# A change to a kernel

A Trainium2 kernel in raw Bass. Each change is traced through the code before it is run; then its result is given, and at the end why.

## The inputs

The reference program's inputs, by name, type and shape:

~~~text
x: float32 [8, 512, 256]
condB_tauraws: float32 [8]
cond_256: float32 [8, 64]
condB_bn2: float32 [8]
cond_1024: float32 [8, 256]
itok_B_0_2: int32 [8]
L0_cond_tau_ctx: float32 []
L0_cond_Wg: float32 [256, 512]
L0_cond_bg: float32 [256]
L0_cond_Wn1: float32 [64, 256]
L0_cond_bn1: float32 [64]
L0_cond_Wsoma: float32 [256, 256]
L0_cond_bsoma: float32 [256]
L0_cond_Wtemp: float32 [256, 256]
L0_cond_btemp: float32 [256]
L0_cond_Wout: float32 [256, 256]
L0_cond_gamma: float32 [256]
L0_cond_beta: float32 [256]
L1_cond_expert_wi: float32 [4, 256, 1024]
L1_cond_expert_wo: float32 [4, 1024, 256]
L1_cond_share_wi: float32 [3, 256, 1024]
L1_cond_share_wo: float32 [3, 1024, 256]
L1_cond_gate_vecs: float32 [3, 4]
L1_cond_gate_w1: float32 [1024, 256]
L1_cond_gate_w2: float32 [256, 4]
~~~

## The kernel

This version passes the check below. Parts that the changes do not touch are left out, as marked.

~~~python
from contextlib import ExitStack
import numpy as np
import concourse.bass as bass
from concourse import mybir
ALU = mybir.AluOpType
ACT = mybir.ActivationFunctionType
F32 = mybir.dt.float32
F32R = mybir.dt.float32r
I32 = mybir.dt.int32
AX_X = mybir.AxisListType.X
P = 128
B, T, E = 8, 512, 256
CT = E // P
# ... lines 14 to 17 left out
NS = 3
TYPES = 3
FFNS = NS + 2
UF = F // 2
# ... lines 22 to 25 left out
LAG = 2
NU = 4
TT = T // P
# ... lines 29 to 31 left out
W_PARTS = (slice(0, W_GATE), slice(W_GATE, W_SOMA), slice(W_SOMA, W_ALL))
(C_BG, C_BSOMA, C_BTEMP, C_GAMMA, C_BETA, C_BN1, C_BN2, C_BLEND, C_TAU, C_GV, C_ALL) = np.cumsum(
    [0, CT, CT, CT, CT, CT, 1, 1, CT * D, D + 1, TYPES * NE]).tolist()
PLAN_TENSOR = {
    0.5: ["mod_hidden"], 1.5: ["soma"], 2.5: ["mod", "gate_hidden"], 4.5: ["wgate"],
    24.5: ["tgate"], 27.5: ["out"], 31.5: ["turn"],
# ... lines 38 to 51 stand in the diff
    PLAN_VECTOR[8.5 + 2 * _d] = [f"ema_out{_d}"]
PLAN_SYNC = {
    3: ["mod"], 4: ["modb0", "modb1"], 8: ["store"], 10: ["modb2"], 14: ["modb3"], 33: ["next_x"],
}
PLANS = {"sync": PLAN_SYNC, "tensor": PLAN_TENSOR, "scalar": PLAN_SCALAR, "vector": PLAN_VECTOR, "gpsimd": {}}
def from_slot(plan, first, head):
    return {**head, **{k: names for k, names in plan.items() if k >= first}}
FIRST_PLANS = {
    "sync": from_slot(PLAN_SYNC, 8, {5: ["mod"], 6: ["modb0", "modb1"]}),
    "tensor": from_slot(PLAN_TENSOR, 8, {2.5: ["mod_hidden"], 3.5: ["soma"], 4.5: ["mod"], 5.5: ["wgate"]}),
    "scalar": from_slot(PLAN_SCALAR, 8, {0.5: ["x_hi"], 1.5: ["ctx_hi"], 3: ["mod_hidden"], 4: ["soma"], 5: ["mod"],
                                         6: ["wgate"]}),
    "vector": from_slot(PLAN_VECTOR, 7.5, {0.5: ["ctx_scan", "x_lo"], 2: ["ctx_lo"], 3.5: ["mod_hidden_lo"],
# ... lines 65 to 77 stand in the diff
def later(count):
    return not isinstance(count, int) or count > 0
def final(f):
    return isinstance(f, int) and f == B - 1
class Period:
    def __init__(self, n, f, n_parity, f_parity, aux_before, plans=PLANS):
        self.n, self.f, self.n_parity, self.f_parity, self.plans = n, f, n_parity, f_parity, plans
        orders = ([], [])
# ... lines 86 to 89 left out
        self.aux = [{name: aux_before[m] + i for i, name in enumerate(order)} for m, order in enumerate(orders)]
# ... lines 91 to 94 left out
def build(nc, x, w_ctx, params, types_row, types_all, shared_wi, shared_wo, expert_wi, expert_wo,
          gate_w1, gate_w2, out):
    mod_scratch = nc.dram_tensor("mod_scratch", [D, T], F32, kind="Internal").ap()
    with ExitStack() as ctx:
        def sb(name, shape, dt=F32):
            return ctx.enter_context(nc.sbuf_tensor(name, shape, dt))
        def sem(name):
            return ctx.enter_context(nc.semaphore(name))
# ... lines 103 to 106 left out
        wi_hi = sb("wi_hi", [P, 2, CT * UF], F32R)
        wi_lo = sb("wi_lo", [P, 2, CT * UF], F32R)
        wo_hi = sb("wo_hi", [P, 2, UT * E], F32R)
        wo_lo = sb("wo_lo", [P, 2, UT * E], F32R)
        hid_hi = sb("hid_hi", [P, NU, T], F32R)
        hid_lo = sb("hid_lo", [P, NU, T], F32R)
# ... lines 113 to 116 left out
        types_sb = sb("types_sb", [1, B], I32)
        types_b = sb("types_b", [P, B], I32)
        types_f = sb("types_f", [P, B])
        y = sb("y", [P, 5, CT, T])
        x2 = sb("x2", [P, 2, CT, T])
        x2_hi = sb("x2_hi", [P, 2, CT, T], F32R)
        x2_lo = sb("x2_lo", [P, 2, CT, T], F32R)
# ... lines 124 to 138 left out
        normed = sb("normed", [P, TT, E])
        ident = sb("ident", [P, P])
# ... lines 141 to 146 left out
        wab = sb("wab", [P, 2, B])
        picks = sb("picks", [P, TYPES, B])
# ... lines 149 to 165 left out
        ps_up = [ctx.enter_context(nc.psum_tensor(f"ps_up{i}", [P, T], F32)) for i in range(NU)]
        ps_down = [ctx.enter_context(nc.psum_tensor(f"ps_down{i}", [P, T], F32)) for i in range(CT)]
        ps_aux = [ctx.enter_context(nc.psum_tensor(f"ps_aux{i}", [P, T], F32)) for i in range(2)]
        par_loaded = sem("par_loaded")
# ... lines 170 to 185 left out
        up_done = sem("up_done")
# ... lines 187 to 189 left out
        y_ready = sem("y_ready")
        experts_ready = sem("experts_ready")
# ... lines 192 to 229 left out
        gate_sig = sem("gate_sig")
        gate_soft = sem("gate_soft")
        mixed = sem("mixed")
        wa_ready = sem("wa_ready")
        out_stored = sem("out_stored")
# ... lines 235 to 240 stand in the diff
        open_modh = sem("open_modh")
        open_mod = sem("open_mod")
        open_modded = sem("open_modded")
        open_wgate = sem("open_wgate")
        open_wsig = sem("open_wsig")
# ... lines 246 to 263 left out
        open_stats = sem("open_stats")
        open_meanvar = sem("open_meanvar")
        open_std = sem("open_std")
        open_rstd = sem("open_rstd")
        open_normed = sem("open_normed")
# ... lines 269 to 274 stand in the diff
            return 4 if i == 1 and parity else i
        raw_wc = y[:, :, :, :].rearrange("p i c t -> p (i c t)")
        open_modulation = y[:, 1:5, :, :]
# ... lines 278 to 283 stand in the diff
            return par[:, c + i:c + i + 1]
        def drive(eng, mixture, beside):
            ctx_uses, gating_uses = (6, 6), (1, 0)
            both_uses = [ctx_uses[m] + gating_uses[m] for m in range(2)]
            def alone(p, slots):
# ... lines 289 to 291 left out
            def run(b, parity, p, last):
                for k in range(SLOTS):
                    for s in p.steps(eng, k):
                        beside(s, k, p)
                    mixture(b, k, parity, last)
# ... lines 297 to 299 left out
            pairs_of_batches = (B - 2) // 2
# ... lines 301 to 306 left out
            before = [ctx_uses[m] + (B - 2) * both_uses[m] for m in range(2)]
            after = [before[m] + gating_uses[m] for m in range(2)]
            run(B - 1, 1, Period(None, B - 2, None, 0, before), True)
            yield "mixture ends"
            alone(Period(None, B - 1, None, 1, after), range(SLOTS))
# ... lines 312 to 319 left out
        def _(sp):
            expert = {}
            def load_wi(b, u):
                b, u, count, buf = unit_of(b, u)
                if later(count - 1):
                    sp.wait_ge(wi_ready, count - 1)
                sp.dma_start(raw_wi[:, buf, :], source(shared_wi, expert_wi, b, u)).then_inc(wi_loaded[buf], 16)
            def load_wo(b, u):
                b, u, count, buf = unit_of(b, u)
                if later(count - 1):
                    sp.wait_ge(wo_ready, count - 1)
                sp.dma_start(raw_wo[:, buf, :], source(shared_wo, expert_wo, b, u)).then_inc(wo_loaded[buf], 16)
            def source(shared, experts, b, u):
                ffn, half = u // 2, u % 2
                if ffn < NS:
                    return shared[ffn, half]
                if (ffn, half) == (NS, 0) and shared is shared_wi:
                    at = b if isinstance(b, int) else bass.ds(b, 1)
                    cell = types_sb[0:1, b:b + 1] if isinstance(b, int) else types_sb[0:1, at]
                    expert["now"] = sp.value_load(cell, min_val=0, max_val=TYPES - 1)
                e = expert["now"] + (ffn - NS)
                return experts[bass.ds(e, 1), half].rearrange("o p f -> (o p) f")
            def load_x(m):
                if later(m * 2):
                    sp.wait_ge(x2_ready, m * 2)
                row = x[m] if isinstance(m, int) else x[bass.ds(m, 1)].rearrange("o p f -> (o p) f")
                sp.dma_start(xt[:, :, :].rearrange("p c t -> p (c t)"), row).then_inc(x_loaded, 16)
            def mixture(b, k, parity, last):
# ... lines 348 to 352 left out
            def beside(step, k, p):
# ... lines 354 to 356 left out
                elif step == "mod":
                    sp.wait_ge(mod_ready, n + 1)
                    sp.dma_start(mod_scratch, mod[:, :]).then_inc(mod_stored, 16)
                elif step.startswith("modb"):
                    q = int(step[-1])
                    if q == 0:
                        sp.wait_ge(mod_stored, n * 16 + 16)
                    if q >= 2:
                        sp.wait_ge(ema_in, (n - 1) * (2 * D) + 4 * (q - 1))
                    sp.dma_start(modb[:, q % 2, :, :], mod_scratch[2 * q:2 * q + 2, :].partition_broadcast(P))\
# ... lines 367 to 373 stand in the diff
                    row = out[f] if isinstance(f, int) else out[bass.ds(f, 1)].rearrange("o p f -> (o p) f")
                    sp.dma_start(row, x2[:, p.f_parity, :, :].rearrange("p c t -> p (c t)")).then_inc(out_stored, 16)
            sp.dma_start(par[:, :], params).then_inc(par_loaded, 16)
            load_x(0)
            for i, part in enumerate(W_PARTS):
                sp.dma_start(raw_wc[:, part], w_ctx[0][:, part]).then_inc(wc_loaded[i], 16)
            sp.dma_start(ident[:, :], w_ctx[1][:, 0:P]).then_inc(ident_loaded, 16)
            sp.dma_start(types_sb[:, :], types_row).then_inc(types_loaded, 16)
            sp.dma_start(types_b[:, :], types_all).then_inc(types_loaded, 16)
# ... lines 383 to 385 left out
            sp.wait_ge(mod_ready, 1)
            sp.dma_start(mod_scratch, mod[:, :]).then_inc(mod_stored, 16)
            sp.wait_ge(mod_stored, 16)
            for i in range(len(W_PARTS)):
                sp.wait_ge(wc_ready[i], 1)
            for q in range(OPEN_SPREAD // 2, D // 2):
                sp.dma_start(open_modulation[:, q, :, :], mod_scratch[2 * q:2 * q + 2, :].partition_broadcast(P))\
                    .then_inc(open_modb[q], 16)
            load_wo(0, 1)
            sp.wait_ge(open_sum, (D - 1) * CT)
            sp.dma_start(gw1[:, :, :].rearrange("p k e -> p (k e)"), gate_w1).then_inc(gw1_loaded, 16)
            sp.dma_start(gw2[:, :, :].rearrange("p k e -> p (k e)"), gate_w2).then_inc(gw2_loaded, 16)
            sp.wait_ge(types_loaded, 32)
# ... lines 399 to 401 left out
            for _ in drive("sync", mixture, beside):
                pass
            sp.wait_ge(out_stored, (B - 1) * 16)
            for c in range(CT):
                sp.wait_ge(last_stored[c], 16)
        @block.tensor
        def _(pe):
            def product(ps, w_hi, w_lo, x_hi, x_lo, start, stop):
# ... lines 410 to 427 stand in the diff
                if j == 0:
                    pe.wait_ge(wo_ready, b * UNITS + (u + 1))
                pe.wait_ge(hid_ready, b * SLOTS + (k + 1))
                for c in range(CT):
                    at = slice(j * E + c * P, j * E + (c + 1) * P)
                    if k % TPF == 0 and ffn == 0 and later(b * 2):
                        pe.wait_ge(experts_ready, b * 2 - (1 - c))
                    if k % TPF == 0 and ffn > 0:
                        pe.wait_ge(y_ready, b * 8 + (2 * ffn - 1 + c))
                    mm = product(ps_down[c][:, :], wo_hi[:, u % 2, at], wo_lo[:, u % 2, at], hid_hi[:, k % NU, :],
                                 hid_lo[:, k % NU, :], k % TPF == 0, k % TPF == TPF - 1)
                mm.then_inc(down_done, 1)
            def mixture(b, k, parity, last):
                if k + LAG < SLOTS:
                    up(b, k + LAG, parity)
                elif not last:
                    up(b + 1, k + LAG - SLOTS, 1 - parity)
                down(b, k)
            def modulation(ps):
                at = slice(W_N2, W_N2 + P)
                pe.matmul(ps, wc_hi[:, at], modh_hi[:, :], start=True, stop=False)
                return pe.matmul(ps, wc_hi[0:H1, at], modh_lo[0:H1, :], start=False, stop=True)
            def project(p, stage, terms):
                for m in range(CT):
                    if later(p.aux[m][stage]):
                        pe.wait_ge(aux_free[m], p.aux[m][stage])
                    for i, (w, xh, xl) in enumerate(terms):
                        at = slice(w + m * P, w + (m + 1) * P)
                        mm = product(ps_aux[m][:, :], wc_hi[:, at], wc_lo[:, at], xh, xl, i == 0, i == len(terms) - 1)
                    mm.then_inc(aux_ready[m], 1)
            def beside(step, k, p):
# ... lines 459 to 463 left out
                elif step == "mod_hidden":
# ... lines 465 to 467 left out
                    for c in range(CT):
                        at = slice(W_N1 + c * P, W_N1 + (c + 1) * P)
                        mm = product(ps_aux[0][:, :], wc_hi[:, at], wc_lo[:, at], xg_hi[:, c, :], xg_lo[:, c, :],
                                     c == 0, c == CT - 1)
                    mm.then_inc(aux_ready[0], 1)
                elif step == "mod":
# ... lines 474 to 476 left out
                    modulation(ps_aux[1][:, :]).then_inc(aux_ready[1], 1)
# ... lines 478 to 480 left out
                elif step == "tgate":
                    pe.wait_ge(temp_split, n)
                    project(p, "tgate", c_terms(W_TEMP))
                elif step == "out":
                    pe.wait_ge(sg_split, n)
                    for t in range(TT):
# ... lines 487 to 490 left out
                        for c in range(CT):
                            tok = slice(t * P, (t + 1) * P)
                            at = slice(W_OUT + c * E, W_OUT + (c + 1) * E)
                            mm = product(ps_aux[bank][:, (t % 2) * E:(t % 2 + 1) * E], xg_hi[:, c, tok],
                                         xg_lo[:, c, tok], wc_hi[:, at], wc_lo[:, at], c == 0, c == CT - 1)
                        if t % 2 == 1:
                            mm.then_inc(aux_ready[bank], 1)
                elif step == "turn":
                    pe.wait_ge(normed_ready, n)
                    for c in range(CT):
                        if later(p.aux[c]["turn"]):
                            pe.wait_ge(aux_free[c], p.aux[c]["turn"])
                        for t in range(TT):
                            mm = pe.transpose(ps_aux[c][:, t * P:(t + 1) * P], normed[:, t, c * P:(c + 1) * P], ident[:, :])
                        mm.then_inc(aux_ready[c], 1)
                elif step == "gate_hidden":
# ... lines 507 to 509 left out
                    pe.matmul(ps_aux[0][:, 0:E], ones[:, :], gpart[:, :], start=True, stop=True).then_inc(aux_ready[0], 1)
            def context(ps, w, xh, xl, start, stop, m=0):
                at = slice(w + m * P, w + (m + 1) * P)
                return product(ps, wc_hi[:, at], wc_lo[:, at], xh, xl, start, stop)
            def fill(place, bank=ps_down[0]):
                for _ in range(FILLERS[place]):
                    pe.matmul(bank[:, 0:P], ones[:, :], ones[:, :], start=True, stop=True)
            def opening():
                pe.wait_ge(consts_ready, 1)
                fill("x")
                pe.wait_ge(wc_ready[0], 1)
                pe.wait_ge(x_ready, 1)
                for c in range(CT):
                    mm = context(ps_up[0][:, :], W_N1 + c * P, xg_hi[:, c, :], xg_lo[:, c, :], c == 0, c == CT - 1)
                mm.then_inc(open_hidden, 1)
                pe.wait_ge(wc_ready[1], 1)
                for m in range(CT):
                    for c in range(CT):
                        context(ps_aux[m][:, :], W_GATE + c * E, xg_hi[:, c, :], xg_lo[:, c, :], c == 0, False, m)
                pe.wait_ge(modh_split, 1)
                modulation(ps_up[1][:, :]).then_inc(open_mod, 1)
                pe.wait_ge(ctx_split, 1)
                for m in range(CT):
                    for c in range(CT):
                        mm = context(ps_aux[m][:, :], W_GATE + (CT + c) * E, ct_hi[:, c, :], ct_lo[:, c, :], False,
                                     c == CT - 1, m)
                    mm.then_inc(open_wgate, 1)
                pe.wait_ge(open_select, OPEN_SPREAD)
                pe.wait_ge(mod_ready, 1)
                for d in range(OPEN_SPREAD):
                    pe.matmul(ps_up[d][:, :], select[:, d, :], mod[:, :], start=True, stop=True).then_inc(open_spread, 1)
                pe.wait_ge(wc_ready[2], 1)
                for m in range(CT):
                    for c in range(CT):
                        mm = context(ps_up[2 + m][:, :], W_SOMA + c * E, xg_hi[:, c, :], xg_lo[:, c, :], c == 0,
                                     c == CT - 1, m)
                    mm.then_inc(open_soma, 1)
                for d in range(D - 1):
                    for c in range(CT):
                        at = d * CT + c
                        pe.wait_ge(open_diag, at + 1)
                        pe.wait_ge(open_trace, at + 1)
                        pe.matmul(ps_down[c][:, :], diag[:, at * P:(at + 1) * P],
                                  open_traces[d % len(open_traces)][:, c, :], start=(d == 0), stop=(d == D - 2))\
                            .then_inc(open_sum, 1)
                for m in range(CT):
                    for c in range(CT):
                        pe.wait_ge(open_temp_split, c + 1)
                        mm = context(ps_aux[m][:, :], W_TEMP + c * E, ct_hi[:, c, :], ct_lo[:, c, :], c == 0,
                                     c == CT - 1, m)
                    mm.then_inc(open_tgate, 1)
                fill("out")
                for h in range(2):
                    pe.wait_ge(open_sg_split, 3 + h)
                    for t in range(2):
                        for c in range(CT):
                            tok = slice((2 * h + t) * P, (2 * h + t + 1) * P)
                            at = slice(W_OUT + c * E, W_OUT + (c + 1) * E)
                            mm = product(ps_up[h][:, t * E:(t + 1) * E], xg_hi[:, c, tok], xg_lo[:, c, tok],
                                         wc_hi[:, at], wc_lo[:, at], c == 0, c == CT - 1)
                    mm.then_inc(open_out, 1)
                pe.wait_ge(ident_loaded, 16)
                for h in range(2):
                    fill(f"normed{h}")
                    pe.wait_ge(open_normed, h + 1)
                    for c in range(CT):
                        for t in range(2):
                            mm = pe.transpose(ps_up[2 + h][:, c * HALF + t * P:c * HALF + (t + 1) * P],
                                              normed[:, 2 * h + t, c * P:(c + 1) * P], ident[:, :])
# ... lines 579 to 592 stand in the diff
                return act.activation(out_ap, in_ap, ACT.Copy)
            def both(t):
                return t[:, :, :].rearrange("p c t -> p (c t)")
            def wi_round(b, u):
                b, u, count, buf = unit_of(b, u)
                act.wait_ge(wi_loaded[buf], b * (UNITS // 2 * 16) + 16 * (u // 2 + 1))
                if later(count * UT - UT):
                    act.wait_ge(up_done, count * UT - UT)
                hi(wi_hi[:, buf, :], raw_wi[:, buf, :]).then_inc(wi_hi_ready, 1)
# ... lines 602 to 607 left out
            def relu(b, k):
                act.wait_ge(up_done, b * SLOTS + (k + 1))
                if later(b * SLOTS + (k + 1 - NU)):
                    act.wait_ge(down_done, b * SLOTS + (k + 1 - NU))
                act.activation(hid_hi[:, k % NU, :], ps_up[k % NU][:, :], ACT.Relu).then_inc(hid_hi_ready, 1)
            def read_out(b, ffn, parity):
                act.wait_ge(down_done, b * SLOTS + (ffn + 1) * TPF)
                if later(b * 8):
                    act.wait_ge(mixed, (b - 1) * 8 + (2 * ffn + 2 if ffn else 0))
                if ffn == NS:
                    act.wait_ge(wa_ready, b + 1)
                for c in range(CT):
                    scale = wa_now[:, 0:1] if ffn == NS else 1.0
                    act.activation(y[:, y_at((ffn + 1) % (NS + 1), parity), c, :], ps_down[c][:, :], ACT.Copy, scale=scale)\
                        .then_inc(y_ready, 1)
            def mixture(b, k, parity, last):
                if k % TPF == 0 and k > 0:
                    read_out(b, k // TPF - 1, parity)
                if k + LAG < SLOTS:
                    relu(b, k + LAG)
                elif not last:
                    relu(b + 1, k + LAG - SLOTS)
# ... lines 630 to 634 left out
            def beside(step, k, p):
                n, f = p.n, p.f
                if step in ("x_hi", "next_x_hi"):
                    m = n + (step == "next_x_hi")
                    act.wait_ge(x_loaded, m * 16 + 16)
                    hi(both(xg_hi), both(xt)).then_inc(x_hi_ready, 1)
                elif step in ("ctx_hi", "next_ctx_hi"):
                    m = n + (step == "next_ctx_hi")
                    act.wait_ge(ctx_ready, m * 2 + 2)
                    hi(both(ct_hi), both(ctxt)).then_inc(ctx_hi_ready, 1)
                elif step == "soma":
                    for c in range(CT):
                        act.wait_ge(aux_ready[c], p.aux[c]["soma"] + 1)
                        act.activation(soma[:, c, :], ps_aux[c][:, :], ACT.Gelu, bias=col(C_BSOMA, c))\
                            .then_inc(aux_free[c], 1)
                elif step == "mod_hidden":
                    act.wait_ge(aux_ready[0], p.aux[0]["mod_hidden"] + 1)
                    act.activation(modh[:, :], ps_aux[0][:, :], ACT.Gelu, bias=col(C_BN1)).then_inc(aux_free[0], 1)
                    act.wait_ge(aux_free[0], p.aux[0]["mod_hidden"] + 1)
                    hi(modh_hi[:, :], modh[:, :]).then_inc(modh_hi_ready, 1)
                elif step == "mod":
                    act.wait_ge(aux_ready[1], p.aux[1]["mod"] + 1)
                    act.activation(mod[:, :], ps_aux[1][0:D, :], ACT.Sigmoid, bias=par[0:D, C_BN2:C_BN2 + 1])\
# ... lines 658 to 660 left out
                elif step in ("wgate", "tgate"):
                    bias = {"wgate": C_BG, "tgate": C_BTEMP}[step]
                    for c in range(CT):
                        act.wait_ge(aux_ready[c], p.aux[c][step] + 1)
                        act.activation(gates[:, c, :], ps_aux[c][:, :], ACT.Sigmoid, bias=col(bias, c))\
# ... lines 666 to 675 left out
                elif step == "turn":
                    if later((n - 1) * 16):
                        act.wait_ge(out_stored, (n - 1) * 16)
                    for c in range(CT):
                        act.wait_ge(aux_ready[c], p.aux[c]["turn"] + 1)
                        act.activation(x2[:, p.n_parity, c, :], ps_aux[c][:, :], ACT.Identity, bias=col(C_BETA, c),
                                       scale=col(C_GAMMA, c)).then_inc(aux_free[c], 1)
                elif step == "x2_hi":
                    act.wait_ge(x2_ready, n * 2 + 2)
                    hi(both(x2_hi[:, p.n_parity, :, :]), both(x2[:, p.n_parity, :, :])).then_inc(x2_hi_ready, 1)
# ... lines 686 to 690 left out
            def opening():
                act.wait_ge(par_loaded, 16)
# ... lines 693 to 697 left out
                for t in range(TYPES):
                    act.activation(pairs[:, t, :], par[:, C_GV + t * NE:C_GV + (t + 1) * NE], ACT.Exp,
                                   bias=soft[:, 4 + t:5 + t], scale=10.0, accum_out=soft[:, 7 + t:8 + t])\
# ... lines 701 to 710 left out
                act.activation(modh[:, :], ps_up[0][:, :], ACT.Gelu, bias=col(C_BN1)).then_inc(open_modh, 1)
# ... lines 712 to 716 left out
                act.activation(mod[:, :], ps_up[1][0:D, :], ACT.Sigmoid, bias=par[0:D, C_BN2:C_BN2 + 1])\
                    .then_inc(open_modded, 1)
                act.wait_ge(open_modded, 1)
                act.activation(mod[:, :], mod[:, :], ACT.Copy, bias=0.5).then_inc(mod_ready, 1)
                for c in range(CT):
                    act.wait_ge(open_wgate, c + 1)
                    act.activation(gates[:, c, :], ps_aux[c][:, :], ACT.Sigmoid, bias=col(C_BG, c)).then_inc(open_wsig, 1)
                act.wait_ge(blend_ready, CT)
                act.wait_ge(ident_loaded, 16)
                for d in range(D - 1):
                    for c in range(CT):
                        at = d * CT + c
                        act.activation(diag[:, at * P:(at + 1) * P], ident[:, :], ACT.Copy, scale=blend_w[:, c, d:d + 1])\
                            .then_inc(open_diag, 1)
                for c in range(CT):
                    act.wait_ge(open_soma, c + 1)
                    act.activation(soma[:, c, :], ps_up[2 + c][:, :], ACT.Gelu, bias=col(C_BSOMA, c))
# ... lines 734 to 741 left out
                for c in range(CT):
                    act.activation(x2[:, 0, c, :], xt[:, c, :], ACT.Identity, bias=col(C_BETA, c)).then_inc(open_base, 1)
                for c in range(CT):
                    act.wait_ge(open_tgate, c + 1)
                    for h in range(2):
                        act.activation(gates[:, c, half(h)], ps_aux[c][:, half(h)], ACT.Sigmoid, bias=col(C_BTEMP, c))\
                            .then_inc(open_tsig, 1)
                    for h in range(2):
                        act.wait_ge(open_sg, 2 * c + h + 1)
                        hi(xg_hi[:, c, half(h)], gates[:, c, half(h)]).then_inc(open_sg_hi, 1)
                act.wait_ge(warm, 3)
                fetch_table(ACT.Sqrt)
                def x2_round(h):
                    act.wait_ge(x2_ready, h + 1)
                    hi(x2_hi[:, 0, :, half(h)], x2[:, 0, :, half(h)]).then_inc(open_x2_hi, 1)
# ... lines 757 to 759 left out
                        .then_inc(open_std, 1)
                x2_round(0)
                x2_round(1)
            opening()
            relu(0, 0)
# ... lines 765 to 770 stand in the diff
                return dve.tensor_tensor(out_ap, in_ap, f32(hi_ap), ALU.subtract)
            def both(t):
                return t[:, :, :].rearrange("p c t -> p (c t)")
            def relu_lo(b, k):
# ... lines 775 to 784 stand in the diff
                if later(b * 2):
                    dve.wait_ge(experts_ready, b * 2)
                source = wab[:, :, b] if isinstance(b, int) else wab[:, :, bass.ds(b, 1)].rearrange("p a o -> p (a o)")
                dve.tensor_copy(wa_now[:, :], source).then_inc(wa_ready, 1)
            def shared_gate_part(b, parity):
                dve.wait_ge(y_ready, b * 8 + 6)
                for i, q in enumerate((2, 3, 4, 5, 6, 7)):
                    first = y[:, y_at(q // 2, parity), q % 2, 0:1]
                    if i == 0:
                        last = dve.tensor_scalar(gpart[:, :], gw1[:, q, :], first, None, ALU.mult)
                    else:
                        dve.wait_ge(gate_part, b * 8 + i)
                        last = dve.scalar_tensor_tensor(gpart[:, :], gw1[:, q, :], first, gpart[:, :], ALU.mult, ALU.add)
                    last.then_inc(gate_part, 1)
            def mixture(b, k, parity, last):
                if k == 0 and not (isinstance(b, int) and b == 0):
                    add_expert_b(b - 1, slice(0, T), experts_ready)
                if k + LAG < SLOTS:
                    relu_lo(b, k + LAG)
                elif not last:
                    relu_lo(b + 1, k + LAG - SLOTS)
                if k == 0:
                    pick_weights(b)
                if k == GATE_PART_SLOT:
                    shared_gate_part(b, parity)
            def mix(f, parity, i):
                at = MIX_ORDER.index(i)
                if at == 0:
                    dve.wait_ge(gate_soft, f * 6 + 6)
                for c in range(CT):
                    if at:
                        dve.wait_ge(mixed, f * 8 + (2 * at - 1 + c))
                    dve.scalar_tensor_tensor(x2[:, parity, c, :], y[:, y_at(i, parity), c, :], g[:, i:i + 1], x2[:, parity, c, :],
                                             ALU.mult, ALU.add).then_inc(mixed, 1)
# ... lines 819 to 831 stand in the diff
                    m = n + (step == "next_x_lo")
                    dve.wait_ge(x_hi_ready, m + 1)
                    lo(both(xg_lo), both(xt), both(xg_hi)).then_inc(x_ready, 1)
                elif step in ("ctx_scan", "next_ctx_scan"):
                    m = n + (step == "next_ctx_scan")
                    dve.wait_ge(x_loaded, m * 16 + 16)
                    for c in range(CT):
                        dve.tensor_tensor_scan(ctxt[:, c, :], alpha[:, D:D + 1].broadcast_to([P, T]), xt[:, c, :], 0.0,
                                               ALU.mult, ALU.add).then_inc(ctx_ready, 1)
                elif step in ("ctx_lo", "next_ctx_lo"):
                    m = n + (step == "next_ctx_lo")
# ... lines 843 to 847 left out
                elif step == "gated":
                    for c in range(CT):
                        dve.wait_ge(aux_free[c], p.aux[c]["wgate"] + 1)
                        dve.tensor_tensor(gates[:, c, :], gates[:, c, :], xt[:, c, :], ALU.mult).then_inc(gated_ready, 1)
                elif step.startswith("ema_in"):
# ... lines 853 to 857 left out
                    for c in range(CT):
                        if d:
                            dve.wait_ge(ema_sum, (n - 1) * (2 * D) + (2 * d - 1 + c))
                        dve.scalar_tensor_tensor(trace[:, c, :], modb[:, d // 2 % 2, d % 2, :], 0.5, gates[:, c, :],
                                                 ALU.add, ALU.mult).then_inc(ema_in, 1)
                    dve.wait_ge(ema_in, (n - 1) * (2 * D) + (2 * d + 1))
                    dve.tensor_tensor_scan(trace[:, 0, :], alpha[:, d:d + 1].broadcast_to([P, T]), trace[:, 0, :], 0.0,
                                           ALU.mult, ALU.add).then_inc(ema_trace, 1)
                elif step.startswith("ema_out"):
                    d = int(step[-1])
                    dve.wait_ge(ema_in, (n - 1) * (2 * D) + (2 * d + 2))
                    dve.tensor_tensor_scan(trace[:, 1, :], alpha[:, d:d + 1].broadcast_to([P, T]), trace[:, 1, :], 0.0,
                                           ALU.mult, ALU.add).then_inc(ema_trace, 1)
                    for c in range(CT):
                        dve.wait_ge(ema_trace, (n - 1) * (2 * D) + (2 * d + 1 + c))
                        if d == 0:
                            last = dve.tensor_scalar(temporal[:, c, :], trace[:, c, :], blend_w[:, c, 0:1], None, ALU.mult)
                        else:
                            last = dve.scalar_tensor_tensor(temporal[:, c, :], trace[:, c, :], blend_w[:, c, d:d + 1],
                                                            temporal[:, c, :], ALU.mult, ALU.add)
                        last.then_inc(ema_sum, 1)
                elif step == "temp_lo":
                    dve.wait_ge(temp_hi_ready, n)
                    lo(both(ct_lo), both(temporal), both(ct_hi)).then_inc(temp_split, 1)
                elif step == "sg":
                    for c in range(CT):
                        dve.wait_ge(aux_free[c], p.aux[c]["tgate"] + 1)
                        dve.tensor_tensor(gates[:, c, :], gates[:, c, :], soma[:, c, :], ALU.mult).then_inc(sg_ready, 1)
                elif step == "sg_lo":
                    dve.wait_ge(sg_hi_ready, n)
                    lo(both(xg_lo), both(gates), both(xg_hi)).then_inc(sg_split, 1)
                elif step == "ln_stats":
                    for t in range(TT):
                        dve.wait_ge(aux_ready[t // 2], p.aux[t // 2]["out"] + 1)
                        dve.bn_stats(stats[:, t, :], ps_aux[t // 2][:, (t % 2) * E:(t % 2 + 1) * E]).then_inc(stats_ready, 1)
# ... lines 893 to 897 left out
                elif step == "ln_norm":
# ... lines 899 to 901 left out
                    for t in range(TT):
                        last = dve.tensor_scalar(normed[:, t, :], ps_aux[t // 2][:, (t % 2) * E:(t % 2 + 1) * E],
                                                 meanvar[:, t, 0:1], rstd[:, t:t + 1], ALU.subtract, ALU.mult)
# ... lines 905 to 908 left out
                elif step == "x2":
                    for c in range(CT):
                        dve.wait_ge(aux_free[c], p.aux[c]["turn"] + 1)
                        dve.tensor_tensor(x2[:, p.n_parity, c, :], x2[:, p.n_parity, c, :], xt[:, c, :], ALU.add)\
                            .then_inc(x2_ready, 1)
                elif step == "x2_lo":
                    dve.wait_ge(x2_hi_ready, n)
                    lo(both(x2_lo[:, p.n_parity, :, :]), both(x2[:, p.n_parity, :, :]),
                       both(x2_hi[:, p.n_parity, :, :])).then_inc(x2_split, 1)
                elif step == "gate_part":
                    if final(f):
                        dve.wait_ge(first_token, 2)
                    else:
                        dve.wait_ge(experts_ready, f * 2 + 2)
                    for i, q in ((6, 0), (7, 1)):
# ... lines 924 to 932 stand in the diff
                            dve.wait_ge(gate_logit, f * 4 + i)
                        dve.scalar_tensor_tensor(gpart[:, :], ps_aux[0][:, 0:E], 0.0, gw2[:, i, :], ALU.max, ALU.mult,
                                                 accum_out=logits[:, i:i + 1]).then_inc(gate_logit, 1)
# ... lines 936 to 941 stand in the diff
                    dve.wait_ge(gate_soft, f * 6 + 1)
                    dve.reciprocal(gexp[:, :], gexp[:, :]).then_inc(gate_soft, 1)
                    dve.wait_ge(gate_soft, f * 6 + 2)
                    dve.tensor_tensor(gexp[:, :], gexp[:, :], gsig[:, :], ALU.mult).then_inc(gate_soft, 1)
                    dve.wait_ge(gate_soft, f * 6 + 3)
                    dve.tensor_reduce(gsum[:, :], gexp[:, :], AX_X, ALU.add).then_inc(gate_soft, 1)
                    dve.wait_ge(gate_soft, f * 6 + 4)
                    dve.reciprocal(grec[:, :], gsum[:, :]).then_inc(gate_soft, 1)
                    dve.wait_ge(gate_soft, f * 6 + 5)
                    dve.tensor_scalar(g[:, :], gexp[:, :], grec[:, :], None, ALU.mult).then_inc(gate_soft, 1)
                elif final(f):
                    if step == "mix0":
                        final_mix(p.f_parity)
                elif step in ("mix0", "mix1", "mix2", "mix3"):
                    mix(f, p.f_parity, int(step[-1]))
            done = [0]
            def step(ins):
                done[0] += 1
                ins.then_inc(consts_chain, 1)
            def sync():
                dve.wait_ge(consts_chain, done[0])
            def maxima_and_decays():
                dve.wait_ge(par_loaded, 16)
# ... lines 965 to 971 left out
                step(dve.tensor_scalar(soft[:, 4:7], soft[:, 10:13], 10.0, None, ALU.mult))
# ... lines 973 to 975 left out
                step(dve.tensor_scalar(alpha[:, :], alpha[:, :], 1.0, None, ALU.add))
# ... lines 977 to 979 left out
            def blend_weights():
# ... lines 981 to 983 left out
                for c in range(CT):
                    dve.tensor_scalar(blend_w[:, c, :], blend_w[:, c, :], soft[:, 13 + c:14 + c], None, ALU.mult)\
                        .then_inc(blend_ready, 1)
            def expert_weights():
# ... lines 988 to 992 left out
                for t in range(TYPES):
                    for s in range(2):
                        step(dve.tensor_scalar(pairs_s[:, 2 * t + s:2 * t + s + 1], pairs[:, t, t + s:t + s + 1],
                                               soft[:, 10 + t:11 + t], None, ALU.mult))
                    step(dve.tensor_scalar(picks[:, t, :], types_f[:, :], float(t), None, ALU.is_equal))
                sync()
                for t in range(TYPES):
                    for s in range(2):
                        if t == 0:
                            step(dve.tensor_scalar(wab[:, s, :], picks[:, t, :], pairs_s[:, s:s + 1], None, ALU.mult))
                        else:
                            step(dve.scalar_tensor_tensor(wab[:, s, :], picks[:, t, :], pairs_s[:, 2 * t + s:2 * t + s + 1],
                                                          wab[:, s, :], ALU.mult, ALU.add))
                    sync()
            def open_input(d):
                if d >= len(open_traces):
                    dve.wait_ge(open_sum, (d - len(open_traces) + 1) * CT)
                if d < OPEN_SPREAD:
                    dve.wait_ge(open_spread, d + 1)
                    modulation = ps_up[d][:, :]
# ... lines 1013 to 1018 left out
            def open_scan(d):
# ... lines 1020 to 1022 left out
                for c in range(CT):
# ... lines 1024 to 1027 left out
                    dve.tensor_tensor_scan(buf[:, c, :], alpha[:, d:d + 1].broadcast_to([P, T]), buf[:, c, :], 0.0,
                                           ALU.mult, ALU.add).then_inc(open_trace, 1)
            def open_norm_in(h):
                dve.wait_ge(open_out, h + 1)
                for t in range(2):
                    dve.bn_stats(stats[:, 2 * h + t, :], ps_up[h][:, t * E:(t + 1) * E]).then_inc(open_stats, 1)
# ... lines 1034 to 1037 left out
            def open_norm_out(h):
# ... lines 1039 to 1042 left out
                for t in range(2):
                    at = 2 * h + t
                    last = dve.tensor_scalar(normed[:, at, :], ps_up[h][:, t * E:(t + 1) * E], meanvar[:, at, 0:1],
                                             rstd[:, at:at + 1], ALU.subtract, ALU.mult)
                last.then_inc(open_normed, 1)
            def open_residual(h):
                dve.wait_ge(open_base, CT)
                dve.wait_ge(open_turn, h + 1)
                for c in range(CT):
                    last = dve.scalar_tensor_tensor(x2[:, 0, c, half(h)], ps_up[2 + h][:, c * HALF:(c + 1) * HALF],
                                                    col(C_GAMMA, c), x2[:, 0, c, half(h)], ALU.mult, ALU.add)
                last.then_inc(x2_ready, 1)
            def open_x2_lo(h):
                dve.wait_ge(open_x2_hi, h + 1)
                return lo(x2_lo[:, 0, :, half(h)], x2[:, 0, :, half(h)], x2_hi[:, 0, :, half(h)])
            def opening():
                maxima_and_decays()
                dve.wait_ge(x_loaded, 16)
                for c in range(CT):
                    dve.tensor_tensor_scan(ctxt[:, c, :], alpha[:, D:D + 1].broadcast_to([P, T]), xt[:, c, :], 0.0,
                                           ALU.mult, ALU.add).then_inc(ctx_ready, 1)
# ... lines 1064 to 1067 left out
                at = slice(W_N2, W_N2 + P)
                lo(wc_hi[H1:P, at], raw_wc[H1:P, at], wc_hi[H1:P, at]).then_inc(wc_ready[0], 1)
# ... lines 1070 to 1076 left out
                for d in range(OPEN_SPREAD):
                    dve.tensor_scalar(select[:, d, :], ones[0:D, :], ident[0:D, d:d + 1], None, ALU.mult)\
# ... lines 1079 to 1083 left out
                for c in range(CT):
                    dve.wait_ge(open_wsig, c + 1)
                    dve.tensor_tensor(gates[:, c, :], gates[:, c, :], xt[:, c, :], ALU.mult).then_inc(gated_ready, 1)
# ... lines 1087 to 1093 left out
                for c in range(CT):
# ... lines 1095 to 1097 left out
                    dve.scalar_tensor_tensor(total[:, c, :], total[:, c, :], blend_w[:, c, D - 1:D], ps_down[c][:, :],
                                             ALU.mult, ALU.add).then_inc(open_temp, 1)
# ... lines 1100 to 1102 left out
                for c in range(CT):
                    for h in range(2):
                        dve.wait_ge(open_tsig, 2 * c + h + 1)
                        dve.tensor_tensor(gates[:, c, half(h)], gates[:, c, half(h)], soma[:, c, half(h)], ALU.mult)\
                            .then_inc(open_sg, 1)
                    for h in range(2):
                        dve.wait_ge(open_sg_hi, 2 * c + h + 1)
                        lo(xg_lo[:, c, half(h)], gates[:, c, half(h)], xg_hi[:, c, half(h)]).then_inc(open_sg_split, 1)
                open_norm_in(0)
                open_norm_out(0)
                open_norm_in(1)
# ... lines 1114 to 1120 stand in the diff
            opening()
            relu_lo(0, 0)
            relu_lo(0, 1)
            way = drive("vector", mixture, beside)
            next(way)
            add_expert_b(B - 1, slice(0, 1), first_token)
            for _ in way:
                pass
        @block.gpsimd
        def _(pool):
            def wi_rest(b, u):
                b, u, count, buf = unit_of(b, u)
                pool.wait_ge(wi_hi_ready, count + 1)
                pool.tensor_tensor(wi_lo[:, buf, :], raw_wi[:, buf, :], f32(wi_hi[:, buf, :]), ALU.subtract)\
# ... lines 1135 to 1140 left out
            def mixture(b, k, parity, last):
# ... lines 1142 to 1146 left out
            def open_input(d):
# ... lines 1148 to 1150 left out
                for c in range(CT):
                    pool.tensor_tensor(open_traces[d % len(open_traces)][:, c, :], open_modulation[:, d // 2, d % 2, :],
                                       gates[:, c, :], ALU.mult).then_inc(open_in_pool, 1)
# ... lines 1154 to 1165 left out
            for _ in drive("gpsimd", mixture, None):
# ... lines 1167 to 1220 left out
~~~

## The check

Each version is built for the chip and then run in the instruction-level simulator with its race detector on. The run must end, and the outputs must be finite and agree with the reference within bounds. A version can fail by a data race, a semaphore race, a deadlock, NaN or inf, wrong values, a read of memory that it has not written, or a refusal by the build. The simulator fills memory that was never written with NaN and refuses most reads of bytes that still belong to an earlier tile. The race detector takes semaphore waits and drains, with what follows from them, as order. Queue order serves between TensorE's matmuls and transposes, except in the row-tile case below; on another engine it does not order a compute instruction's write after an earlier compute instruction's read, whatever the distance. It also counts as data races, when nothing orders them, two engines on one PSUM bank and 32-partition quadrant, reads included; two matmuls from different row tiles of one tiling mode into one bank and quadrant; and two Pool instructions in which different Q7 cores both read or both write the same 16 partitions, the cores being counted from each operand's start partition. A wait on an engine's compute instruction covers its earlier compute instructions. Most reads of SBUF or PSUM bytes last written under another tensor's name are refused, padding included.

## Change 1, to the kernel above

~~~diff
--- before.py
+++ after.py
@@ -38,14 +38,14 @@
 }
 PLAN_SCALAR = {
     1: ["mod_hidden"], 2: ["soma"], 3: ["mod"], 4: ["gate_exp"], 5: ["wgate"],
-    23.5: ["temp_hi"], 25: ["tgate"], 26: ["sg_hi"], 29: ["ln_sqrt"], 32: ["turn"], 33.5: ["x2_hi"],
-    35.5: ["next_x_hi"], 38: ["next_ctx_hi"],
+    23.5: ["temp_hi"], 25: ["tgate"], 26: ["sg_hi"], 29: ["ln_sqrt"], 32.5: ["turn"], 34: ["x2_hi"],
+    36: ["next_x_hi"], 38.5: ["next_ctx_hi"],
 }
 PLAN_VECTOR = {
     0.5: ["gate_part"], 1.5: ["mod_hidden_lo"], 3.5: ["gate_logits"],
     4.5: ["gate_soft", "mix1", "mix2"], 5.5: ["mix3"], 6: ["gated"], 6.5: ["mix0"],
-    24: ["temp_lo"], 25.5: ["sg"], 26: ["sg_lo"], 28.5: ["ln_stats"], 29.5: ["ln_norm"], 32.5: ["x2"], 34: ["x2_lo"],
-    36: ["next_x_lo"], 36.5: ["next_ctx_scan"], 38.5: ["next_ctx_lo"],
+    24: ["temp_lo"], 25.5: ["sg"], 26: ["sg_lo"], 28.5: ["ln_stats"], 29.5: ["ln_norm"], 33: ["x2"], 34.5: ["x2_lo"],
+    36.5: ["next_x_lo"], 37: ["next_ctx_scan"], 39: ["next_ctx_lo"],
 }
 for _d in range(D):
     PLAN_VECTOR[7.5 + 2 * _d] = [f"ema_in{_d}"]
@@ -65,13 +65,13 @@
                                            7: ["gated"]}),
     "gpsimd": {},
 }
-FILLERS = {"x": 10, "out": 9, "normed0": 6, "normed1": 8, "x2": 14, "gate": 5}
+FILLERS = {"x": 10, "out": 9, "normed0": 6, "normed1": 8, "x2": 8, "gate": 5, "mix": 12}
 OPEN_SPREAD = 2
 OPEN_VECTOR_INPUTS = {0: 0, 1: 1, 4: 3, 6: 5}
 GATE_PART_SLOT = 33
 MIX_ORDER = (1, 2, 3, 0)
 HALF = T // 2
-FINAL_MIXES = ((1, 0), (1, 1), (2, 0), (2, 1), (3, 0), (0, 0), (3, 1), (0, 1))
+FINAL_OWN = P
 AUX_BANKS = {"mod_hidden": (0,), "mod": (1,), "gate_hidden": (0,)}
 GATING = {"gate_hidden", "gate_logits", "gate_exp", "gate_part", "gate_soft",
           "mix0", "mix1", "mix2", "mix3", "store"}
@@ -235,6 +235,9 @@
         last_stored = sems("last_stored", CT)
         gw1_loaded = sem("gw1_loaded")
         gw2_loaded = sem("gw2_loaded")
+        final_diag = sem("final_diag")
+        final_sum = sem("final_sum")
+        final_added = sem("final_added")
         first_token = sem("first_token")
         warm = sem("warm")
         open_hidden = sem("open_hidden")
@@ -269,6 +272,7 @@
         open_turn = sem("open_turn")
         open_base = sem("open_base")
         open_x2_hi = sem("open_x2_hi")
+        open_x2_split = sem("open_x2_split")
         def f32(ap):
             return ap.bitcast(F32)
         def y_at(i, parity):
@@ -278,6 +282,7 @@
         diag = gw1[:, :, :].rearrange("p k e -> p (k e)")
         open_traces = [trace[:, :, :], temporal[:, :, :], x2[:, 0, :, :], x2[:, 1, :, :], ctxt[:, :, :],
                        y[:, 0, :, :]]
+        final_gates = normed[:, :, :].rearrange("p t e -> p (t e)")
         def half(h):
             return slice(h * HALF, (h + 1) * HALF)
         def col(c, i=0):
@@ -367,7 +372,9 @@
                         .then_inc(modb_loaded[q % 2], 16)
                 elif step == "store" and final(f):
                     for c in range(CT):
-                        sp.wait_ge(mixed, f * 8 + 1 + max(at for at, (_, tile) in enumerate(FINAL_MIXES) if tile == c))
+                        sp.wait_ge(mixed, f * 8 + 7 + c)
+                        if c == 1:
+                            sp.wait_ge(final_added, 1)
                         sp.dma_start(out[f][:, c * T:(c + 1) * T], x2[:, p.f_parity, c, :]).then_inc(last_stored[c], 16)
                 elif step == "store":
                     sp.wait_ge(mixed, f * 8 + 8)
@@ -410,18 +417,19 @@
                 pe.matmul(ps, w_hi, x_hi, start=start, stop=False)
                 pe.matmul(ps, w_hi, x_lo, start=False, stop=False)
                 return pe.matmul(ps, w_lo, x_hi, start=False, stop=stop)
-            def up(b, k, parity):
+            def up(b, k, parity, tokens=slice(0, T), done=True):
                 u, j = k // UT, k % UT
-                if k == 0:
+                if k == 0 and tokens.stop == T:
                     pe.wait_ge(x2_split, b + 1)
                 if j == 0:
                     pe.wait_ge(wi_ready, b * UNITS + (u + 1))
-                ps = ps_up[k % NU][:, :]
+                ps = ps_up[k % NU][:, tokens]
                 for c in range(CT):
                     at = slice(c * UF + j * P, c * UF + (j + 1) * P)
-                    mm = product(ps, wi_hi[:, u % 2, at], wi_lo[:, u % 2, at], x2_hi[:, parity, c, :],
-                                 x2_lo[:, parity, c, :], c == 0, c == CT - 1)
-                mm.then_inc(up_done, 1)
+                    mm = product(ps, wi_hi[:, u % 2, at], wi_lo[:, u % 2, at], x2_hi[:, parity, c, tokens],
+                                 x2_lo[:, parity, c, tokens], c == 0, c == CT - 1)
+                if done:
+                    mm.then_inc(up_done, 1)
             def down(b, k):
                 u, j = k // UT, k % UT
                 ffn = k // TPF
@@ -579,14 +587,22 @@
                     mm.then_inc(open_turn, 1)
                 fill("x2")
             opening()
-            pe.wait_ge(par_loaded, 16)
-            up(0, 0, 0)
-            up(0, 1, 0)
+            pe.wait_ge(open_x2_split, 1)
+            for h in range(2):
+                for k in range(LAG):
+                    up(0, k, 0, half(h), done=(h == 1))
             way = drive("tensor", mixture, beside)
             next(way)
             fill("gate", ps_aux[1])
             for _ in way:
                 pass
+            fill("mix", ps_down[0])
+            pe.wait_ge(experts_ready, B * 2)
+            for at, i in enumerate(MIX_ORDER):
+                pe.wait_ge(final_diag, at + 1)
+                mm = pe.matmul(ps_aux[1][:, FINAL_OWN:T], final_gates[:, i * P:(i + 1) * P],
+                               y[:, y_at(i, (B - 1) % 2), 1, FINAL_OWN:T], start=(at == 0), stop=(at == 3))
+            mm.then_inc(final_sum, 1)
         @block.scalar
         def _(act):
             def hi(out_ap, in_ap):
@@ -765,6 +781,10 @@
             relu(0, 1)
             for _ in drive("scalar", mixture, beside):
                 pass
+            act.wait_ge(gate_soft, B * 6)
+            for i in MIX_ORDER:
+                act.activation(final_gates[:, i * P:(i + 1) * P], ident[:, :], ACT.Copy, scale=g[:, i:i + 1])\
+                    .then_inc(final_diag, 1)
         @block.vector
         def _(dve):
             def lo(out_ap, in_ap, hi_ap):
@@ -775,10 +795,10 @@
                 dve.wait_ge(hid_hi_ready, b * SLOTS + (k + 1))
                 dve.scalar_tensor_tensor(hid_lo[:, k % NU, :], ps_up[k % NU][:, :], 0.0, f32(hid_hi[:, k % NU, :]),
                                          ALU.max, ALU.subtract).then_inc(hid_ready, 1)
-            def add_expert_b(b, tokens, done):
+            def add_expert_b(b, tokens, done, tiles=range(CT)):
                 dve.wait_ge(down_done, b * SLOTS + SLOTS)
                 dve.wait_ge(y_ready, b * 8 + 8)
-                for c in range(CT):
+                for c in tiles:
                     dve.scalar_tensor_tensor(y[:, 0, c, tokens], ps_down[c][:, tokens], wa_now[:, 1:2], y[:, 0, c, tokens],
                                              ALU.mult, ALU.add).then_inc(done, 1)
             def pick_weights(b):
@@ -819,13 +839,15 @@
             def final_mix(parity):
                 dve.wait_ge(gate_soft, (B - 1) * 6 + 6)
                 dve.wait_ge(experts_ready, B * 2)
-                placed = {}
-                for at, (i, c) in enumerate(FINAL_MIXES):
-                    if c in placed:
-                        dve.wait_ge(mixed, (B - 1) * 8 + placed[c])
-                    placed[c] = at + 1
-                    dve.scalar_tensor_tensor(x2[:, parity, c, :], y[:, y_at(i, parity), c, :], g[:, i:i + 1],
-                                             x2[:, parity, c, :], ALU.mult, ALU.add).then_inc(mixed, 1)
+                for at, i in enumerate(MIX_ORDER):
+                    for c, tokens in ((0, slice(0, T)), (1, slice(0, FINAL_OWN))):
+                        if at:
+                            dve.wait_ge(mixed, (B - 1) * 8 + (2 * at - 1 + c))
+                        dve.scalar_tensor_tensor(x2[:, parity, c, tokens], y[:, y_at(i, parity), c, tokens], g[:, i:i + 1],
+                                                 x2[:, parity, c, tokens], ALU.mult, ALU.add).then_inc(mixed, 1)
+                dve.wait_ge(final_sum, 1)
+                dve.tensor_tensor(x2[:, parity, 1, FINAL_OWN:T], ps_aux[1][:, FINAL_OWN:T], x2[:, parity, 1, FINAL_OWN:T],
+                                  ALU.add).then_inc(final_added, 1)
             def beside(step, k, p):
                 n, f = p.n, p.f
                 if step in ("x_lo", "next_x_lo"):
@@ -924,9 +946,9 @@
                         dve.wait_ge(gate_part, f * 8 + i)
                         dve.scalar_tensor_tensor(gpart[:, :], gw1[:, q, :], y[:, 0, q, 0:1], gpart[:, :], ALU.mult,
                                                  ALU.add).then_inc(gate_part, 1)
+                elif step == "gate_logits":
                     if final(f):
-                        add_expert_b(f, slice(1, T), experts_ready)
-                elif step == "gate_logits":
+                        add_expert_b(f, slice(1, T), experts_ready, [0])
                     dve.wait_ge(aux_ready[0], p.aux[0]["gate_hidden"] + 1)
                     for i in range(4):
                         if i:
@@ -936,6 +958,8 @@
                     dve.wait_ge(gate_logit, f * 4 + 4)
                     dve.nop().then_inc(aux_free[0], 1)
                     dve.tensor_reduce(gmax[:, :], logits[:, :], AX_X, ALU.max, negate=True).then_inc(gate_max, 1)
+                    if final(f):
+                        add_expert_b(f, slice(1, T), experts_ready, [1])
                 elif step == "gate_soft":
                     dve.wait_ge(gate_sig, f + 1)
                     dve.tensor_scalar(gexp[:, :], gsig[:, :], -1.0, 1.0, ALU.mult, ALU.add).then_inc(gate_soft, 1)
@@ -1114,7 +1138,7 @@
                 open_norm_out(1)
                 open_residual(0)
                 open_residual(1)
-                open_x2_lo(0)
+                open_x2_lo(0).then_inc(open_x2_split, 1)
                 open_x2_lo(1).then_inc(x2_split, 1)
                 dve.wait_ge(gw1_loaded, 16)
                 dve.wait_ge(gw2_loaded, 16)
~~~

### Trace

1. Hunks in order.
   - PLAN_SCALAR and PLAN_VECTOR: `turn`, `x2_hi`, `next_*`, `x2` and `x2_lo` move half a slot later.
   - Constants: filler "x2" goes 14→8, "mix" is new with 12, and `FINAL_OWN = P` replaces FINAL_MIXES.
   - New semaphores: final_diag, final_sum, final_added, open_x2_split.
   - `final_gates` is a view of `normed`.
   - Final store: waits are now `mixed` f*8+7+c, plus final_added for c=1.
   - `up`: gains token slices and an optional increment.
   - Opening tail: `up(0,0)` and `up(0,1)` are split in halves, and the par_loaded wait is dropped.
   - TensorE tail: filler into ps_down[0], then four matmuls into ps_aux[1].
   - ScalarE tail: four diagonal writes.
   - `add_expert_b` gets a tile list.
   - `final_mix` covers tile 0 whole and tile 1 tokens 0:128, then adds the PSUM sum.
   - Final expert addition moves from `gate_part` into `gate_logits`: tile 0 at its start, tile 1 at its end.
   - `open_x2_lo(0)` now increments open_x2_split.

2. Plan shift. New vector keys are 33, 34.5, 36.5, 37 and 39; new scalar keys are 32.5, 34, 36 and 38.5. None collides with another key, and the ema entries lie at 7.5+2d and 8.5+2d. `sp` issues next_x at slot 33 and waits on x2_ready, which vector raises at 33 without waiting for `sp`. TensorE's `up(b+1,0)` comes with k=38 and waits on x2_split, raised from 34.5. Scalar's next_ctx_hi at 38.5 follows vector's scan at 37, and vector's next_ctx_lo at 39 follows scalar. Scalar also issues relu(b+1,0) at 38 and vector relu_lo at 38, in a consistent order. No cycle appears in the printed steps.

3. Opening halves. Does `up(0,k,0,half(0))` write ps_up[0] and ps_up[1] while they are still read? Their earlier contents are the open_out products, read by `open_norm_in` and `open_norm_out` on VectorE. Those are issued before `open_x2_lo(0)`, whose increment is the awaited open_x2_split, and a wait on an engine's compute instruction covers its earlier compute instructions. x2_hi half 0 is ordered through `dve.wait_ge(open_x2_hi, h + 1)`. For h=1, `tokens.stop == T` with k=0 makes TensorE wait on x2_split 1 before the second half. `mm.then_inc(up_done, 1)` fires only for h=1, so the totals for k=0 and k=1 stay at 1 and 2.

4. Do the halves disturb accumulation? Each half's six matmuls finish before the other half's `start=True` for the same bank. The Trainium skill's PSUM page says `first_mm` clears bits over the 2 KiB bank but not data, so a completed half 0 keeps its values when half 1 starts. The par_loaded wait guarded no operand of `up`: it reads wi and x2 tiles only.

5. Final counts. `final_mix` emits (at,c) in the order 00,01,10,11,20,21,30,31. At at=1, c=0 it waits for base+1, raised by 00; c=1 waits for base+2. At at=3 the waits are base+5 and base+6. Tile 0's last increment is number 7 and tile 1's is number 8, matching `f * 8 + 7 + c`. Tile 1's tail is added after final_sum and counted by final_added, which the store waits on.

6. Diagonal matmul. Scalar waits gate_soft B*6 = 48, which is (B-1)*6+6, the last `g` write. It writes `normed` as four 128-column blocks; TT*E = 1024 columns are available. Earlier TensorE transposes read `normed`; their aux_ready was awaited by scalar's own `turn`. TensorE waits final_diag at+1, and y is complete by `pe.wait_ge(experts_ready, B * 2)`. The output is 384 fp32 columns, inside one bank. VectorE's `tensor_tensor` takes one PSUM input and one SBUF input, which is legal.

7. Is the moved expert addition free of a cycle? For f=7, `gate_logits` first runs tile 0 with slice(1,T), whose down_done and y_ready come from the mixture, already ended. It then waits aux_ready[0] from gate_hidden, which needs gate_part, issued earlier on VectorE. Tile 1 follows gate_max. Together they bring experts_ready from 14 to 16. No cycle shows.

8. The filler "mix". After `for _ in way`, TensorE runs `fill("mix", ps_down[0])`: twelve matmuls with `start=True` into `bank[:, 0:P]`, columns 0 to 127 on all partitions. Who still reads ps_down[0]? `add_expert_b(f, slice(1, T), experts_ready, [0])` reads `ps_down[0][:, 1:T]`, the last batch's expert result. Columns 1 to 127 overlap, and the bank is the same in every quadrant.

9. What orders them? TensorE's last step in the drive is gate_hidden: it needs gpart, which VectorE finishes in `gate_part` before `gate_logits` begins. Lines 507-509, with its exact waits, are left out. A wait for gate_part covers VectorE work up to the final gpart write; the tile 0 addition comes after that write in VectorE's stream. The `experts_ready` wait that would cover it stands below the filler: `fill("mix", ps_down[0])` and then `pe.wait_ge(experts_ready, B * 2)`.

10. Can the reverse chain close it? VectorE waits `aux_ready[0]` only after the tile 0 addition, and TensorE waits on nothing that follows that addition before filling. The first-token addition is covered through `first_token` and gate_part, but it reads column 0 only. So after gate_part both engines are released together: VectorE to read 511 columns of ps_down[0], TensorE to do one gate_hidden matmul and then overwrite that bank.

11. Could a hidden wait in gate_hidden cover it? It would have to await experts_ready 15 for the last batch; the diff leaves those lines unchanged. A wait for all 16 would deadlock, since tile 1 comes after aux_ready[0]. The printed lines support no such cover.

12. The effect: the PSUM page says a TensorE write against a VectorE read of one bank and quadrant raises PSUM_COLLISION and is not arbitrated. Even a late read would take filler sums of ones products instead of expert output. The detector reports missing order whichever lands first.

13. Weighing. The opening halves, final counts, diagonal operands and plan shift close on printed waits. The unordered pair is the filler write to ps_down[0] against VectorE's tile 0 read in `gate_logits`. Wrong values would only follow from it. The forecast is a data race at the final tail.

Verdict before the run: it fails with a data race (chance of passing: 5 in 100).

### Result

The version failed with a data race.

~~~text
PsumBankConflict: PSUM bank conflict (core 0): PE WRITE(ps_down0) and the earlier DVE READ(ps_down0) both use PSUM bank 4, partitions 0-31, and nothing orders them: the earlier instruction is DVE instruction #1174 and engine PE is only synchronized with DVE instructions through #1173.
Prior Instruction I-6632 : DVE TensorScalarPtr wait:S[y_ready]>=64 out=[dt.float32@y_set+1:[[5120, 128], [1, 511]]] in=[dt.float32@ps_down0_set+1:[[512, 128], [1, 511]], dt.float32@wa_now_set+1:[[2, 128], [1, 1]], dt.float32@y_set+1:[[5120, 128], [1, 511]]] op0=AluOpType.mult reverse0=False op1=AluOpType.add reverse1=False apply_transpose=False is_tensor_scalar_addr=False is_scalar_tensor_tensor=True is_tensor_tensor_scan=False negate_second_output=False  update:S[experts_ready]++1
Current Instruction I-3574 :  PE Matmult out=[dt.float32@ps_down0_set:[[512, 128], [1, 128]]] in=[dt.float32@ones_set:[[128, 128], [1, 128]], dt.float32@ones_set:[[128, 128], [1, 128]]] start_tensor_calc=True stop_tensor_calc=True tile_size=(128, 128) tile_position=(0, 0) 
~~~

## Trying a fix

Steps 8 to 10 found it: PE's Matmult into ps_down0 is the "mix" filler; DVE #1174 is the 511-column expert addition, while PE is synchronized only through #1173. The filler needs an idle bank; ps_aux[1] already takes "gate" and keeps it ahead of the experts_ready wait.

~~~diff
--- before.py
+++ after.py
@@ -597,5 +597,5 @@
             for _ in way:
                 pass
-            fill("mix", ps_down[0])
+            fill("mix", ps_aux[1])
             pe.wait_ge(experts_ready, B * 2)
             for at, i in enumerate(MIX_ORDER):
~~~

The "gate" filler already writes ps_aux[1] after its last reader, and the final period uses only ps_aux[0] for gate_hidden. The new filler precedes the diagonal matmuls in TensorE's queue, and their first start=True clears its bits; VectorE reads only columns 128 to 511, after final_sum. No count changes. The remaining risk is a fault in the diagonal sum or stores that the earlier stop hid. Chance of passing: 90 in 100.

The patched version passed the check.

The pass confirms that the filler in `ps_aux[1]` has its order and that no second fault shows in the diagonal sum or the final stores; the patched version was not run on a chip. The patch cures the fault. It adds no wait and gives up nothing: all twelve "mix" fillers still stand above `pe.wait_ge(experts_ready, B * 2)`. No other printed place needs mending.

## Why change 1 failed

The rule that decides the case comes from the check: a write on one engine and a read on another, in one PSUM bank and 32-partition quadrant, must be ordered by a wait, and a wait further down the writer's stream does not cover it. In the passing kernel the printed code puts no filler after the drive, and `down_done` orders the earlier `ps_down` products before the read. The collision and wrong reads of step 12 could also occur on a chip (not run).

The trace in hindsight. Steps 8 to 10 decided it, and they hold. Steps 9 and 10 leaned on the left-out `gate_hidden` lines, and step 11 argued against a hidden wait there; the message settles that doubt, as TensorE's order reaches only #1173. Step 2's `k=38` rests on `SLOTS`, which is not printed. The patched version's pass supports the closures of steps 3 to 7 in the simulator only.

To carry over. When a filler matmul is added to keep TensorE busy, list the accesses that other engines make to its PSUM bank and quadrants, reads and writes alike. Check that for each earlier one a wait covering it stands above the filler, not only above the next useful matmul, and that each later one is ordered after the filler.
